# A change to a kernel

A Trainium2 kernel in raw Bass. Each change is traced through the code before it is run; then its result is given, and at the end why.

## The inputs

From the reference program:

~~~python
kernel_name = 'mk_macaron_d1_jaxref_r8_fdc018'
_drawn_inputs = setup_inputs
def setup_inputs(seed: int=0):
    np.random.seed(seed)
    _w = jnp.asarray
    def _L0_attn_setup():
        import jax, jax.numpy as jnp
        import numpy as np
        D_MODEL = 256
        N_HEADS = 16
        HEAD_DIM = D_MODEL // N_HEADS
        key = jax.random.key(seed)
        ks = jax.random.split(key, 5)
        b, l, d = (2, 256, D_MODEL)
        x = jax.random.normal(ks[0], (b, l, d), dtype=jnp.float32)
        s_qkv = 1.0 / np.sqrt(d)
        W_qkv = jax.random.uniform(ks[1], (3 * d, d), dtype=jnp.float32, minval=-s_qkv, maxval=s_qkv)
        b_qkv = jax.random.uniform(ks[2], (3 * d,), dtype=jnp.float32, minval=-s_qkv, maxval=s_qkv)
        W_out = jax.random.uniform(ks[3], (d, d), dtype=jnp.float32, minval=-s_qkv, maxval=s_qkv)
        b_out = jax.random.uniform(ks[4], (d,), dtype=jnp.float32, minval=-s_qkv, maxval=s_qkv)
        return {'x': x, 'W_qkv': W_qkv, 'b_qkv': b_qkv, 'W_out': W_out, 'b_out': b_out}
    _L0_attn_in = _L0_attn_setup()
    def _L0_ffn_setup():
        import jax, jax.numpy as jnp
        import numpy as np
        HIDDEN = 256
        N_EXPERTS = 8
        N_SHARED = 2
        TOP_K = 2
        MOE_FF = 176
        SHARED_FF = N_SHARED * MOE_FF
        SCALE = 2.5
        BATCH, SEQ = (2, 128)
        key = jax.random.key(seed)
        ks = jax.random.split(key, 8)
        s = 0.02
        return {'hidden_states': jax.random.normal(ks[0], (BATCH, SEQ, HIDDEN), jnp.float32), 'gate_w': jax.random.normal(ks[1], (N_EXPERTS, HIDDEN), jnp.float32) * s, 'shared_wg': jax.random.normal(ks[2], (SHARED_FF, HIDDEN), jnp.float32) * s, 'shared_wu': jax.random.normal(ks[3], (SHARED_FF, HIDDEN), jnp.float32) * s, 'shared_wd': jax.random.normal(ks[4], (HIDDEN, SHARED_FF), jnp.float32) * s, 'exp_wg': jax.random.normal(ks[5], (N_EXPERTS, MOE_FF, HIDDEN), jnp.float32) * s, 'exp_wu': jax.random.normal(ks[6], (N_EXPERTS, MOE_FF, HIDDEN), jnp.float32) * s, 'exp_wd': jax.random.normal(ks[7], (N_EXPERTS, HIDDEN, MOE_FF), jnp.float32) * s}
    _L0_ffn_in = _L0_ffn_setup()
    _d = {'L0_attn_x': _L0_attn_in['x'], 'L0_attn_W_qkv': _L0_attn_in['W_qkv'], 'L0_attn_b_qkv': _L0_attn_in['b_qkv'], 'L0_attn_W_out': _L0_attn_in['W_out'], 'L0_attn_b_out': _L0_attn_in['b_out'], 'L0_ffn_gate_w': _L0_ffn_in['gate_w'], 'L0_ffn_shared_wg': _L0_ffn_in['shared_wg'], 'L0_ffn_shared_wu': _L0_ffn_in['shared_wu'], 'L0_ffn_shared_wd': _L0_ffn_in['shared_wd'], 'L0_ffn_exp_wg': _L0_ffn_in['exp_wg'], 'L0_ffn_exp_wu': _L0_ffn_in['exp_wu'], 'L0_ffn_exp_wd': _L0_ffn_in['exp_wd']}
    _x0 = _d['L0_attn_x']
    _d['L0_attn_x'] = jax.random.normal(jax.random.fold_in(jax.random.key(seed), 1), (4, 1024, 256), dtype=_x0.dtype)
    del _x0
    return _d
def setup_inputs(seed=0):
    import zlib
    import numpy as np
    out = dict(_drawn_inputs(seed))
    spreads = {}
    factors = {'L0_ffn_shared_wg': 2.873,
     'L0_ffn_shared_wu': 2.839,
     'L0_ffn_shared_wd': 2.84,
     'L0_ffn_gate_w': 3.099,
     'L0_ffn_exp_wg': 2.689}
    for name, (base, spread) in spreads.items():
        noise = np.random.default_rng([zlib.crc32(name.encode()), seed]).standard_normal(out[name].shape)
        drawn = base * np.exp(spread * noise) if base else spread * noise
        out[name] = jnp.asarray(drawn.astype(out[name].dtype))
    for name, factor in factors.items():
        out[name] = (out[name] * factor).astype(out[name].dtype)
    return out
~~~

## The kernel

This version passes the check below. Parts that the changes do not touch are left out, as marked.

~~~python
from contextlib import ExitStack
import concourse.bass as bass
from concourse import mybir
ALU = mybir.AluOpType
ACT = mybir.ActivationFunctionType
AX = mybir.AxisListType
F32 = mybir.dt.float32
F32R = mybir.dt.float32r
BF16 = mybir.dt.bfloat16
I32 = mybir.dt.int32
U32 = mybir.dt.uint32
ds = bass.ds
P = 128
# ... lines 14 to 25 left out
def since(n, k):
    return not isinstance(n, int) or n >= k
def until(n, k, total):
    return not isinstance(n, int) or n + k < total
def half(n, k):
    return n // 2 if isinstance(n, int) else (n - k % 2) // 2
def semaphores(nc, stack, tag):
# ... lines 33 to 36 left out
    def sem(name):
        made.append(nc.alloc_semaphore(f"{tag}_{name}"))
        return made[-1]
    stack.callback(clear)
    return sem
class Shapes:
    def __init__(self, x, w_up, w_down, gate):
        self.B, self.L, self.D = x.shape
        self.T = self.B * self.L
        self.NT = self.T // P
        self.NC = self.D // P
        self.NU = w_up.shape[1]
        self.E = gate.shape[1]
# ... lines 50 to 70 stand in the diff
        W12 = sb("W12", [P, TOP_K, NT])
        slots_u = sb("slots_u", [P, TOP_K, NT], U32)
        tok_u = sb("tok_u", [P, NJ], U32)
        unit_i = sb("unit_i", [P, NJ], I32)
        X2 = X[:, :, :].rearrange("p t d -> p (t d)")
        MV2 = MV[:, :, :].rearrange("p t s -> p (t s)")
        NW = NT // 4
        assert NW <= NU <= NW + 2
        with ExitStack() as c1:
            sem = semaphores(nc, c1, f"{tag}1")
            def sb1(name, shape, dt=F32):
                return c1.enter_context(nc.sbuf_tensor(f"{tag}1_{name}", shape, dt))
            def ps1(name, shape):
                return c1.enter_context(nc.psum_tensor(f"{tag}1_{name}", shape, F32))
# ... lines 85 to 142 left out
            consts = sem("consts")
# ... lines 144 to 164 left out
            rows = sem("rows")
# ... lines 166 to 168 left out
            PRE = sb1("PRE", [P, E * NT])
            TOT = sb1("TOT", [P, E * NT])
            def down_parts(u):
                if u == 0:
# ... lines 173 to 179 stand in the diff
                return 3 * (u + 1) - (u >= 1)
            block = c1.enter_context(nc.Block())
            @block.sync
            def _(sp):
                sp.dma_start(GW[:, :, :], gate.rearrange("(c p) e -> p c e", p=P)).then_inc(gate_in, 16)
                def load_unit(u):
# ... lines 186 to 190 left out
                    for at, rows, dst in down_parts(u):
                        src = w_shared[at:at + rows, :] if u < NS else w_down[u - NS, at:at + rows, :]
                        sp.dma_start(stageD[0:rows, b, dst, :], src).then_inc(raw_in[b], 16)
# ... lines 194 to 200 left out
            def _(pool):
                nc.gpsimd.iota(prio_i[:, :], pattern=[[-1, E]], base=E, channel_multiplier=0).then_inc(consts, 1)
                nc.gpsimd.iota(row_i[:, :], pattern=[[1, P]], base=0, channel_multiplier=0).then_inc(consts, 1)
                nc.gpsimd.iota(par_i[:, :], pattern=[[0, 1]], base=0, channel_multiplier=1).then_inc(consts, 1)
                nc.gpsimd.memset(ones_b[:, :], 1.0).then_inc(consts, 1)
                nc.gpsimd.memset(ones_f[:, :], 1.0).then_inc(consts, 1)
                pool.wait_ge(consts, 5)
                nc.gpsimd.affine_select(out=lower_t[:, :], in_=ones_b[:, :], compare_op=ALU.is_gt, fill=0.0,
                                        base=0, pattern=[[1, P]], channel_multiplier=-1).then_inc(consts, 1)
                for u in range(NU):
# ... lines 211 to 216 left out
                    for _, rows, slot in down_parts(u):
                        if u < NS:
                            chunk = 2 if slot == 1 else u
                            hi, lo = WSh[0:rows, chunk, :], WSl[0:rows, chunk, :]
                        else:
                            wd = slice((u - NS) * D, (u - NS + 1) * D)
                            hi, lo = WDh[slot][:, wd], WDl[slot][:, wd]
# ... lines 224 to 226 left out
                for n in range(8):
# ... lines 228 to 231 left out
                    nc.gpsimd.tensor_tensor(TSEL[:, n % 2, :, 1, :], EQT[:, n % 2, :, :],
                                            tile_of[:, n * CH:(n + 1) * CH].unsqueeze(2).to_broadcast(shape),
                                            ALU.mult).then_inc(tile_ids, 1)
            @block.scalar
            def _(act):
                act.wait_ge(rstd_in, 1)
                nc.scalar.activation(RSTD[:, :], RSTD[:, :], ACT.Sqrt).then_inc(rstd_out, 1)
                def x_high(w, k, i):
# ... lines 240 to 242 left out
                    nc.scalar.activation(xh[:, k, :, i * P:(i + 1) * P],
                                         ps_x[i][:, 0:D].rearrange("p (c n) -> p c n", c=2),
                                         ACT.Copy).then_inc(xh_done, 1)
                def weights_high(u, b):
                    act.wait_ge(raw_in[b], raw_target(u, b))
                    nc.scalar.activation(WUh[:, :, ds(u * (2 * FF), 2 * FF)],
                                         stage[:, b, :].rearrange("p (c f) -> p c f", c=2),
                                         ACT.Copy).then_inc(weights_hi, 1)
# ... lines 251 to 288 left out
            def _(dve):
# ... lines 290 to 394 left out
                for n in range(8):
# ... lines 396 to 402 left out
                    nc.vector.tensor_tensor(RSEL[:, n % 2, :, :],
                                            row_f[:, :].unsqueeze(1).to_broadcast([P, CH, P]),
                                            RF[:, part].unsqueeze(2).to_broadcast([P, CH, P]),
                                            ALU.is_equal).then_inc(rows, 1)
# ... lines 407 to 411 left out
            def _(pe):
# ... lines 413 to 445 left out
                pe.wait_ge(consts, 6)
# ... lines 447 to 449 left out
                for n in range(8):
                    pe.wait_ge(rows, n + 1)
# ... lines 452 to 456 left out
                                                start=n == 0 and g == 0, stop=n == 7 and g == CH - 1)
                    last.then_inc(tok_done, 1)
        expert_stage(nc, tag, S, ident, WUh, WUl, WDh, WDl, tok_u, unit_i, xn_dram, y_dram)
        shared_stage(nc, tag, S, X, ST, MV, RSTD, W12, slots_u, ident, WUh, WUl, WSh, WSl, y_dram, out_dram)
# ... lines 461 to 467 stand in the diff
        def ps(name):
            return [c2.enter_context(nc.psum_tensor(f"{tag}2_{name}{i}", [P, 512], F32)) for i in range(2)]
        sem = semaphores(nc, c2, f"{tag}2")
# ... lines 471 to 481 stand in the diff
        xl_done = sem("xl_done")
        up_done = sem("up_done")
        silu_done = sem("silu_done")
        h_ready = sem("h_ready")
        hT_done = sem("hT_done")
        hh_done = sem("hh_done")
# ... lines 488 to 493 left out
        def _(pool):
            for j in range(NJ):
# ... lines 496 to 502 left out
        def _(sp):
# ... lines 504 to 506 left out
            for k in range(4):
                sp.wait_ge(y_out[k], 16 * (NJ // 4))
        @block.scalar
        def _(act):
            def y_copy(j, k):
# ... lines 512 to 514 left out
                nc.scalar.activation(YS[:, k, :], ps_y[k % 2][:, 0:D], ACT.Copy).then_inc(y_copied, 1)
            def x_high(j, k):
                act.wait_ge(xT_done, j + 1)
                if since(j, 2):
                    act.wait_ge(up_done, j - 1)
                nc.scalar.activation(xs[0][:, k % 2, :], ps_x[k % 2][:, 0:D], ACT.Copy).then_inc(xh_done, 1)
            def h_high(j, k):
# ... lines 522 to 528 stand in the diff
                    x_high(j + 1, (k + 1) % 4)
                act.wait_ge(up_done, j + 1)
                if since(j, 2):
                    act.wait_ge(h_ready, j - 1)
                nc.scalar.activation(SG[:, k % 2, :], ps_u[k % 2][:, 0:FF], ACT.Silu).then_inc(silu_done, 1)
                if since(j, 1):
                    h_high(j - 1, (k - 1) % 4)
                if since(j, 2):
                    y_copy(j - 2, (k - 2) % 4)
            h_high(NJ - 1, 3)
            y_copy(NJ - 2, 2)
# ... lines 540 to 553 stand in the diff
                if until(j, 1, NJ):
                    x_low(j + 1, (k + 1) % 4)
# ... lines 556 to 562 stand in the diff
            h_low(NJ - 1, 3)
        @block.tensor
        def _(pe):
            W_up, W_down = (WUh, WUl), (WDh, WDl)
            units = {}
            kept = [pe.alloc_register(f"{tag}_kept_unit{i}") for i in range(2)]
            def unit_of(j, k, turn=0):
                if turn == -1:
                    return bass.RuntimeValue.of_register_unchecked(kept[k - U], min_val=NS, max_val=NU - 1)
                if k not in units:
                    units[k] = pe.value_load(unit_i[0:1, ds(j, 1)], min_val=NS, max_val=NU - 1)
# ... lines 574 to 576 left out
            def transpose_x(j, k):
                pe.wait_ge(gathered[k % 4], 16 * (quarter(j, k % 4) + 1))
                for c in range(2):
                    last = nc.tensor.transpose(ps_x[k % 2][:, c * P:(c + 1) * P], XG[:, k % 4, c * P:(c + 1) * P],
                                               ident[:, :])
                last.then_inc(xT_done, 1)
            def up(j, k):
                unit = unit_of(j, k)
                pe.wait_ge(xl_done, j + 1)
                plan = split_passes(2)
                for i, (c, a, b) in enumerate(plan):
                    last = nc.tensor.matmul(ps_u[k % 2][:, 0:2 * FF], xs[a][:, k % 2, c * P:(c + 1) * P],
                                            W_up[b][:, c, ds(unit * (2 * FF), 2 * FF)],
# ... lines 590 to 600 stand in the diff
                unit = unit_of(j, k, turn)
                pe.wait_ge(hl_done, j + 1)
                if since(j, 2):
# ... lines 604 to 611 stand in the diff
            U = 12
            transpose_x(0, 0)
            for j, k in steps(pe, NJ, U):
                if k == 0:
                    units.clear()
                if until(j, 1, NJ):
# ... lines 618 to 623 left out
            transpose_h(NJ - 1, U - 1)
# ... lines 625 to 628 left out
def shared_stage(nc, tag, S, X, ST, MV, RSTD, W12, slots_u, ident, WUh, WUl, WSh, WSl, y_dram, out_dram):
    D, FF, NT, NS = S.D, S.FF, S.NT, S.NS
    HC = 3
    HF = NS * FF
    with ExitStack() as c3:
        def sb(name, shape, dt=F32):
            return c3.enter_context(nc.sbuf_tensor(f"{tag}3_{name}", shape, dt))
        def ps(name):
            return [c3.enter_context(nc.psum_tensor(f"{tag}3_{name}{i}", [P, 512], F32)) for i in range(2)]
        sem = semaphores(nc, c3, f"{tag}3")
        XN = sb("XN", [P, 4, D])
        xs = [sb("xh", [P, 2, D], F32R), sb("xl", [P, 2, D], F32R)]
        SG = sb("SG", [P, 2, FF])
        H = sb("H", [P, 2, HC * P])
        hs = [sb("hh", [P, 2, HC * P], F32R), sb("hl", [P, 2, HC * P], F32R)]
        YG = sb("YG", [P, 4, TOP_K, D])
        ST2 = ST[:, :, :].rearrange("p t s -> p (t s)")
        ps_x, ps_u, ps_h, ps_y = ps("ps_x"), ps("ps_u"), ps("ps_h"), ps("ps_y")
# ... lines 647 to 649 left out
        zeroed = sem("zeroed")
# ... lines 651 to 659 left out
        hh_done = sem("hh_done")
# ... lines 661 to 777 left out
        def _(pe):
# ... lines 779 to 803 left out
            def down(t, k):
# ... lines 805 to 808 left out
                for i, (c, a, b) in enumerate(plan):
                    rows = min(P, HF - c * P)
# ... lines 811 to 827 left out
def attention(nc, S, X, ST, MV, ident, w_qkv, b_qk, b_v, w_out, b_out):
    with ExitStack() as ctx:
        V = ctx.enter_context(nc.sbuf_tensor("V", [P, S.NT, S.HEADS, S.HD + 1], F32))
        qk_dram = nc.dram_tensor("qk_scratch", (S.B, S.G, 2, P, S.L), F32, kind="Internal").ap()
# ... lines 832 to 835 left out
def project_stage(nc, S, X, ST, MV, ident, w_qkv, b_qk, b_v, V, qk_dram, x_dram):
    D, NT, HD, HEADS, G, L = S.D, S.NT, S.HD, S.HEADS, S.G, S.L
    GF = D // G
    W = 4 * P
    assert G == 4
    NW = S.T // W
    with ExitStack() as c:
        def sb(name, shape, dt=F32):
            return c.enter_context(nc.sbuf_tensor(f"p_{name}", shape, dt))
        def ps(name, n=2):
            return [c.enter_context(nc.psum_tensor(f"p_{name}{i}", [P, 512], F32)) for i in range(n)]
        sem = semaphores(nc, c, "p")
# ... lines 848 to 929 left out
        def _(dve):
# ... lines 931 to 958 left out
            nc.vector.tensor_tensor(Wl[:, 0, :], WR[:, 0, :], Wh[:, 0, :].bitcast(F32),
                                    ALU.subtract).then_inc(weights, 1)
# ... lines 961 to 963 left out
            for w, k in steps(dve, NW, 2):
                for g in range(G):
# ... lines 966 to 971 left out
                    dve.wait_ge(qkh_done, G * w + g + 1)
                    nc.vector.scalar_tensor_tensor(QKl[:, g, :], ps_qk[g % 2][:, :], BQK[:, g:g + 1],
                                                   QKh[:, g, :].bitcast(F32), ALU.add,
                                                   ALU.subtract).then_inc(qkl_done, 1)
# ... lines 976 to 983 left out
        def _(pe):
# ... lines 985 to 996 left out
            for w, k in steps(pe, NW, 2):
                pe.wait_ge(xl_done, 4 * w + 4)
                for g in range(G):
                    if until(w, 1, NW):
                        transpose_x(w + 1, g)
                    if g >= 2 or since(w, 1):
                        pe.wait_ge(qkl_done, G * w + g - 1)
# ... lines 1004 to 1013 left out
def softmax_stage(nc, S, ident, V, ATT, qk_dram):
    D, NT, HD, HEADS, G, L = S.D, S.NT, S.HD, S.HEADS, S.G, S.L
    NG = S.B * G
    NQ = L // P
    W = 512
    GH = HEADS // G
    GF = D // G
    V1 = HD + 1
    R = 3 * HD
    RM = R + 2
    TILE = P // 2
    SCALE = float(HD) ** -0.5
    NEG = -1e30
    B_STEPS = [(hf, i) for hf in range(2) for i in range(4 * hf + 4)]
    NB = len(B_STEPS)
    DIAGONAL = [n for n, (hf, i) in enumerate(B_STEPS) if i >= 4 * hf]
    A_UNITS = []
    for i in range(NQ):
        for s in range(1 + i // 4):
            keys = min((i + 1) * P - s * W, W)
# ... lines 1034 to 1045 stand in the diff
    b_cost = [GH * (min(W, (hf + 1) * W - i * P)) for hf, i in B_STEPS]
    A_BESIDE = [[] for _ in B_STEPS]
    gone = 0
    for one in beside:
        step = next(n for n in range(NB) if gone * sum(b_cost) < sum(b_cost[:n + 1]) * sum(a_cost))
# ... lines 1051 to 1060 stand in the diff
        def ps(name, shape):
            return c.enter_context(nc.psum_tensor(f"s_{name}", shape, F32))
        sem = semaphores(nc, c, "s")
        def ring(name, n):
            return [sem(f"{name}{i}") for i in range(n)]
        QO = [sb(f"QO{i}", [P, 2, L], F32R) for i in range(4)]
        KO = [sb(f"KO{i}", [P, 2, L], F32R) for i in range(4)]
        VG = [sb(f"VG{i}", [P, NQ, GH * V1]) for i in range(4)]
        PR = sb("PR", [P, SLOTS, 2, W])
        MX = sb("MX", [P, 2, 2, NQ, 2])
        NM = sb("NM", [P, GH * NQ])
        NMh = sb("NMh", [GH * NQ, P], F32R)
# ... lines 1073 to 1098 stand in the diff
        masked = sem("masked")
        pv_done = sem("pv_done")
# ... lines 1101 to 1108 stand in the diff
        def _(sp):
            def load(g):
                k = g % 4
                if g >= 4:
                    sp.wait_ge(pv_done, NB * (g - 3))
                for part, (q, kk) in enumerate(((0, 0), (0, 1), (1, 0))):
                    for c in range(2):
                        rows = slice(c * TILE + part * HD, c * TILE + (part + 1) * HD)
                        keys = qk_dram[g // G, g % G, kk, GF:2 * GF, :].rearrange("(h e c) l -> c e h l", h=2, c=2)
                        sp.dma_start(KO[k][rows, :, :].bitcast(F32), keys[c]).then_inc(operands[k], 16)
                        queries = qk_dram[g // G, g % G, q, 0:GF, :].rearrange("(h e c) l -> c e h l", h=2, c=2)
                        sp.dma_start(QO[k][rows, :, :].bitcast(F32), queries[c]).then_inc(operands[k], 16)
# ... lines 1121 to 1127 stand in the diff
                        sp.dma_start(QO[k][row:row + 1, :, :].bitcast(F32),
                                     src[c * 2 * NQ:(c + 1) * 2 * NQ, :].bitcast(F32)).then_inc(max_rows[k], 16)
            for g in range(4):
                sp.wait_ge(ones, 2 * g + 2)
                load(g)
            place_max(0)
            for g in range(NG):
                if g + 1 < NG:
                    place_max(g + 1)
                if g + 4 < NG:
                    load(g + 4)
        @block.gpsimd
# ... lines 1140 to 1148 stand in the diff
                batch = V2[:, ds(g // G * NQ, NQ), g % G * GH * V1:(g % G + 1) * GH * V1]
                nc.gpsimd.tensor_copy(VG[g % 4][:, :, :], batch).then_inc(values, 1)
            for g in range(3):
                prepare(g)
            for g in range(NG):
                k = g % 4
                for n in range(NB):
                    if n in DIAGONAL:
                        for pair in range(2):
                            u = 2 * n + pair
                            pool.wait_ge(exp_done, GH * NB * g + 2 * u + 2)
                            tile = PR[:, u % SLOTS, :, 0:P]
                            nc.gpsimd.affine_select(out=tile, in_=tile, compare_op=ALU.is_ge, fill=0.0, base=0,
                                                    pattern=[[0, 2], [1, P]], channel_multiplier=-1)\
                                .then_inc(masked, 1)
                    if n == 3 and until(g, 3, NG):
                        prepare(g + 3)
        @block.scalar
        def _(act):
            def max_high(g, k):
                act.wait_ge(maxT_done, g + 1)
# ... lines 1170 to 1181 stand in the diff
                    lo = max(0, i * P - hf * W)
                    for h in range(GH):
                        u = GH * n + h
                        act.wait_ge(b_done[u % 2], GH // 2 * NB * g + u // 2 + 1)
                        if h == 0 and (n >= SLOTS // 2 or since(g, 1)):
                            act.wait_ge(pv_done, NB * g + n + 1 - SLOTS // 2)
                        nc.scalar.activation(PR[:, u // 2 % SLOTS, u % 2, 0:W - lo], ps_b[u % RING][:, lo:W], ACT.Exp,
                                             scale=SCALE).then_inc(exp_done, 1)
                    if n == 4:
                        copy_output(g, 0)
                    if n == MAX_T and until(g, 1, NG):
# ... lines 1193 to 1195 left out
        def _(dve):
            for k in range(4):
                for c in range(2):
                    rows = slice(c * TILE + 32, (c + 1) * TILE)
                    nc.vector.memset(KO[k][rows, :, :].bitcast(F32), 1.0).then_inc(ones, 1)
            nc.vector.memset(ps_o[:, :], 0.0)
            nc.vector.memset(MX[:, :, :, :, :], -3e38).then_inc(presets, 1)
            dve.wait_ge(presets, 1)
            def a_units(g, units):
                for v in units:
                    i, s, hp, heads, keys = A_UNITS[v]
                    if v == 0 and since(g, 1):
# ... lines 1208 to 1255 stand in the diff
            def a_units(g, k, units):
# ... lines 1257 to 1272 stand in the diff
                            rows = slice(c * TILE, c * TILE + R)
                            last = nc.tensor.matmul(banks[c][:, at:at + keys], QO[k][rows, hp, i * P:(i + 1) * P],
                                                    KO[k][rows, hp, s * W:s * W + keys], start=not diagonal,
                                                    stop=True, skip_group_check=True)
# ... lines 1277 to 1300 stand in the diff
                if n == 0:
                    pe.wait_ge(values, g + 1)
                if i == 0 and (n > 0 or since(g, 1)):
                    pe.wait_ge(o_copied, 2 * g + hf)
                pe.wait_ge(exp_done, GH * NB * g + GH * (n + 1))
                if n in DIAGONAL:
                    pe.wait_ge(masked, 2 * len(DIAGONAL) * g + 2 * DIAGONAL.index(n) + 2)
                for h in range(GH):
                    last = nc.tensor.matmul(ps_o[32 * h:32 * h + V1, lo:W], VG[k][:, i, h * V1:(h + 1) * V1],
                                            PR[:, (2 * n + h // 2) % SLOTS, h % 2, 0:W - lo],
# ... lines 1311 to 1330 stand in the diff
            a_units(1, 1, range(AHEAD))
# ... lines 1332 to 1349 stand in the diff
                pv_step(g, k, NB - 1)
            turn_output(NG - 1, 1)
def output_stage(nc, S, X, ST, ident, w_out, b_out, x_dram):
    D, NT = S.D, S.NT
    with ExitStack() as c:
        def sb(name, shape, dt=F32):
            return c.enter_context(nc.sbuf_tensor(f"o_{name}", shape, dt))
        def ps(name):
            return [c.enter_context(nc.psum_tensor(f"o_{name}{i}", [P, 512], F32)) for i in range(4)]
        sem = semaphores(nc, c, "o")
# ... lines 1360 to 1365 left out
        ps_x, ps_y = ps("ps_x"), ps("ps_y")
# ... lines 1367 to 1399 left out
        def _(act):
            def fix_rows(t, k):
                if since(t, 4):
                    act.wait_ge(xT_done, t - 3)
                nc.scalar.activation(AT[:, k, :], X2[:, ds(t * D, D)], ACT.Copy).then_inc(row_ready, 1)
            def x_high(t, k):
# ... lines 1406 to 1408 left out
                nc.scalar.activation(xs[0][:, k, :], ps_x[k][:, 0:D], ACT.Copy).then_inc(xh_done, 1)
# ... lines 1410 to 1465 left out
def macaron(nc, x, w_up, w_down, w_shared, gate, w_qkv, b_qk, b_v, w_out, b_out, out):
    S = Shapes(x, w_up, w_down, gate)
    x_rows = x.rearrange("b l d -> (b l) d")
    out_rows = out.rearrange("b l d -> (b l) d")
    with ExitStack() as ctx:
        xn_dram = nc.dram_tensor("xn_scratch", (S.T, S.D), F32, kind="Internal").ap()
        y_dram = nc.dram_tensor("y_scratch", (S.NJ * P, S.D), F32, kind="Internal").ap()
        X = ctx.enter_context(nc.sbuf_tensor("X", [P, S.NT, S.D], F32))
        ST = ctx.enter_context(nc.sbuf_tensor("ST", [P, S.NT, 6], F32))
        MV = ctx.enter_context(nc.sbuf_tensor("MV", [P, S.NT, 2], F32))
        ident = ctx.enter_context(nc.sbuf_tensor("ident", [P, P], F32))
# ... lines 1477 to 1481 left out
        ident_done = nc.alloc_semaphore("ident_done")
        with nc.Block() as block:
# ... lines 1484 to 1496 left out
            def _(pool):
                nc.gpsimd.memset(ident[:, :], 0.0).then_inc(ident_done, 1)
                pool.wait_ge(ident_done, 1)
                nc.gpsimd.affine_select(out=ident[:, :], in_=ident[:, :], compare_op=ALU.not_equal, fill=1.0,
                                        base=0, pattern=[[-1, P]], channel_multiplier=1).then_inc(ident_done, 1)
# ... lines 1502 to 1505 left out
def kernel(**inputs):
# ... lines 1507 to 1530 left out
    for name, v in laid.items():
        arrays[f"in_{name}"] = np.ascontiguousarray(v)
        args.append(nc.dram_tensor(f"in_{name}", v.shape, mybir.dt.from_np(v.dtype), kind="ExternalInput").ap())
    shape = a["attn_x"].shape
    args.append(nc.dram_tensor("out", shape, F32, kind="ExternalOutput").ap())
# ... lines 1536 to 1538 left out
~~~

## The check

Each version is built for the chip and then run in the instruction-level simulator with its race detector on. The run must end, and the outputs must be finite and agree with the reference within bounds. A version can fail by a data race, a semaphore race, a deadlock, NaN or inf, wrong values, a read of memory that it has not written, or a refusal by the build. The simulator fills memory that was never written with NaN and refuses most reads of bytes that still belong to an earlier tile.

## Change 1, to the kernel above

~~~diff
--- before.py
+++ after.py
@@ -50,21 +50,21 @@
         self.NS = self.NU - self.E
         self.FF = w_up.shape[2] // 2
         self.NJ = self.T * TOP_K // P + self.E
-        self.TAIL = self.FF - P
+        self.FH = self.FF // 2
         self.HD = 16
         self.HEADS = self.D // self.HD
         self.G = self.HEADS // 4
-        assert self.NS == 2 and self.NC == 2 and 0 < self.TAIL < P and self.NT % 4 == 0 and self.NJ % 4 == 0
+        assert self.NS == 2 and self.NC == 2 and 2 * self.FH == self.FF and P // 2 < self.FH <= P and self.NT % 4 == 0 and self.NJ % 4 == 0
 def feed_forward(nc, tag, S, X, ST, MV, ident, w_up, w_down, w_shared, gate, xn_dram, y_dram, out_dram):
-    D, NT, NU, NS, FF, E, NJ, TAIL = S.D, S.NT, S.NU, S.NS, S.FF, S.E, S.NJ, S.TAIL
+    D, NT, NU, NS, FF, E, NJ, FH = S.D, S.NT, S.NU, S.NS, S.FF, S.E, S.NJ, S.FH
     NG = NT * TOP_K
     with ExitStack() as ctx:
         def sb(name, shape, dt=F32):
             return ctx.enter_context(nc.sbuf_tensor(f"{tag}_{name}", shape, dt))
         WUh = sb("WUh", [P, 2, NU * 2 * FF], F32R)
         WUl = sb("WUl", [P, 2, NU * 2 * FF], F32R)
-        WDh = [sb("WDh0", [P, E * D], F32R), sb("WDh1", [TAIL, E * D], F32R)]
-        WDl = [sb("WDl0", [P, E * D], F32R), sb("WDl1", [TAIL, E * D], F32R)]
+        WDh = [sb(f"WDh{c}", [FH, E * D], F32R) for c in range(2)]
+        WDl = [sb(f"WDl{c}", [FH, E * D], F32R) for c in range(2)]
         WSh = sb("WSh", [P, 3, D], F32R)
         WSl = sb("WSl", [P, 3, D], F32R)
         RSTD = sb("RSTD", [P, NT])
@@ -173,7 +173,7 @@
                     return [(0, P, 0), (2 * P, NS * FF - 2 * P, 1)]
                 if u == 1:
                     return [(P, P, 0)]
-                return [(0, P, 0), (P, TAIL, 1)]
+                return [(0, FH, 0), (FH, FH, 1)]
             def raw_target(u, b):
                 return 48 * (half(u, b) + 1) - 16 * b
             def hi_target(u):
@@ -461,7 +461,7 @@
 def split_passes(n_chunks):
     return [(c, a, b) for c in range(n_chunks) for a, b in ((0, 0), (0, 1), (1, 0))]
 def expert_stage(nc, tag, S, ident, WUh, WUl, WDh, WDl, tok_u, unit_i, xn_dram, y_dram):
-    D, FF, NU, NS, NJ, TAIL = S.D, S.FF, S.NU, S.NS, S.NJ, S.TAIL
+    D, FF, NU, NS, NJ, FH = S.D, S.FF, S.NU, S.NS, S.NJ, S.FH
     with ExitStack() as c2:
         def sb(name, shape, dt=F32):
             return c2.enter_context(nc.sbuf_tensor(f"{tag}2_{name}", shape, dt))
@@ -471,11 +471,10 @@
         XG = sb("XG", [P, 4, D])
         xs = [sb("xh", [P, 2, D], F32R), sb("xl", [P, 2, D], F32R)]
         SG = sb("SG", [P, 2, FF])
-        H = sb("H", [P, 2, 2 * P])
-        hs = [sb("hh", [P, 2, 2 * P], F32R), sb("hl", [P, 2, 2 * P], F32R)]
+        H = sb("H", [P, 2, FF])
+        hs = [sb("hh", [FH, 2, 2 * P], F32R), sb("hl", [FH, 2, 2 * P], F32R)]
         YS = sb("YS", [P, 4, D])
         ps_x, ps_u, ps_h, ps_y = ps("ps_x"), ps("ps_u"), ps("ps_h"), ps("ps_y")
-        zeroed = sem("zeroed")
         gathered = [sem(f"gathered{i}") for i in range(4)]
         xT_done = sem("xT_done")
         xh_done = sem("xh_done")
@@ -522,7 +521,7 @@
                 act.wait_ge(hT_done, j + 1)
                 if since(j, 2):
                     act.wait_ge(y_done, j - 1)
-                nc.scalar.activation(hs[0][:, k % 2, :], ps_h[k % 2][:, 0:2 * P], ACT.Copy).then_inc(hh_done, 1)
+                nc.scalar.activation(hs[0][:, k % 2, :], ps_h[k % 2][0:FH, 0:2 * P], ACT.Copy).then_inc(hh_done, 1)
             x_high(0, 0)
             for j, k in steps(act, NJ, 4):
                 if until(j, 1, NJ):
@@ -540,14 +539,13 @@
             y_copy(NJ - 1, 3)
         @block.vector
         def _(dve):
-            nc.vector.memset(H[:, :, FF:2 * P], 0.0).then_inc(zeroed, 1)
             def x_low(j, k):
                 dve.wait_ge(xh_done, j + 1)
                 nc.vector.tensor_tensor(xs[1][:, k % 2, :], ps_x[k % 2][:, 0:D],
                                         xs[0][:, k % 2, :].bitcast(F32), ALU.subtract).then_inc(xl_done, 1)
             def h_low(j, k):
                 dve.wait_ge(hh_done, j + 1)
-                nc.vector.tensor_tensor(hs[1][:, k % 2, :], ps_h[k % 2][:, 0:2 * P],
+                nc.vector.tensor_tensor(hs[1][:, k % 2, :], ps_h[k % 2][0:FH, 0:2 * P],
                                         hs[0][:, k % 2, :].bitcast(F32), ALU.subtract).then_inc(hl_done, 1)
             x_low(0, 0)
             for j, k in steps(dve, NJ, 4):
@@ -556,7 +554,7 @@
                 dve.wait_ge(silu_done, j + 1)
                 if since(j, 2):
                     dve.wait_ge(hT_done, j - 1)
-                nc.vector.tensor_tensor(H[:, k % 2, 0:FF], SG[:, k % 2, :], ps_u[k % 2][:, FF:2 * FF],
+                nc.vector.tensor_tensor(H[:, k % 2, :], SG[:, k % 2, :], ps_u[k % 2][:, FF:2 * FF],
                                         ALU.mult).then_inc(h_ready, 1)
                 if since(j, 1):
                     h_low(j - 1, (k - 1) % 4)
@@ -590,11 +588,9 @@
                                             start=i == 0, stop=i == len(plan) - 1)
                 last.then_inc(up_done, 1)
             def transpose_h(j, k):
-                if isinstance(j, int) and j == 0:
-                    pe.wait_ge(zeroed, 1)
                 pe.wait_ge(h_ready, j + 1)
                 for c in range(2):
-                    last = nc.tensor.transpose(ps_h[k % 2][:, c * P:(c + 1) * P], H[:, k % 2, c * P:(c + 1) * P],
+                    last = nc.tensor.transpose(ps_h[k % 2][0:FH, c * P:(c + 1) * P], H[:, k % 2, c * FH:(c + 1) * FH],
                                                ident[:, :])
                 last.then_inc(hT_done, 1)
             def down(j, k, turn=0):
@@ -604,8 +600,7 @@
                     pe.wait_ge(y_copied, j - 1)
                 plan = split_passes(2)
                 for i, (c, a, b) in enumerate(plan):
-                    rows = P if c == 0 else TAIL
-                    last = nc.tensor.matmul(ps_y[k % 2][:, 0:D], hs[a][0:rows, k % 2, c * P:(c + 1) * P],
+                    last = nc.tensor.matmul(ps_y[k % 2][:, 0:D], hs[a][:, k % 2, c * P:(c + 1) * P],
                                             W_down[b][c][:, ds((unit - NS) * D, D)],
                                             start=i == 0, stop=i == len(plan) - 1)
                 last.then_inc(y_done, 1)
@@ -1034,12 +1029,12 @@
             wide = min(W // keys, 2)
             A_UNITS += [(i, s, hp, wide, keys) for hp in range(0, 2, wide)]
     RING = 3
-    while len(A_UNITS) % RING:
+    HALVES = 2
+    while (len(A_UNITS) + HALVES + 1) % 2:
         at = max(n for n, unit in enumerate(A_UNITS) if unit[3] > 1)
-        i, s, h, heads, keys = A_UNITS[at]
-        A_UNITS[at:at + 1] = [(i, s, h, 1, keys), (i, s, h + 1, heads - 1, keys)]
+        i, s, hp, heads, keys = A_UNITS[at]
+        A_UNITS[at:at + 1] = [(i, s, hp, 1, keys), (i, s, hp + 1, heads - 1, keys)]
     NA = len(A_UNITS)
-    NA2 = 2 * NA
     a_cost = [heads * keys + 64 for _, _, _, heads, keys in A_UNITS]
     AHEAD = next(v for v in range(NA) if sum(a_cost[:v]) * 3 >= sum(a_cost))
     beside = [(1, v) for v in range(AHEAD, NA)] + [(2, v) for v in range(AHEAD)]
@@ -1051,10 +1046,37 @@
         A_BESIDE[step].append(one)
         gone += a_cost[one[1]]
     MAX_T = 1 + max(n for n in range(NB) if (1, NA - 1) in A_BESIDE[n])
+    OUT_T = MAX_T - 1
+    USES = []
+    for n in range(NB):
+        beside = [("a",) + one for one in A_BESIDE[n]]
+        USES += beside[:1]
+        if n == 1:
+            USES.append(("out", -1, 1))
+        if n == OUT_T:
+            USES.append(("out", 0, 0))
+        if n == MAX_T:
+            USES.append(("max", 1, 0))
+        USES += beside[1:]
+    NU = len(USES)
+    FIRST = NA + 1 + AHEAD
+    def slot_use(g, what, ahead, index=0):
+        at = USES.index((what, ahead, index))
+        if not isinstance(g, int):
+            return FIRST - 1 + NU * g + at, (FIRST - 1 + at) % 2
+        q = FIRST + sum(0 <= n + use[1] < NG for n in range(g + 1) for use in USES[:at if n == g else NU])
+        return q, q % 2
+    def slot_of_a(g, v):
+        if isinstance(g, int) and g * NA + v < NA + AHEAD:
+            q = v + g * (NA + 1)
+            return q, q % 2
+        ahead = 1 if v >= AHEAD else 2
+        return slot_use(g - ahead, "a", ahead, v)
     SLOTS = 6
     LOAD = 12 * 16
     PLACE = 4 * 16
-    assert GH == 4 and D // G == 64 and GH * NB % RING == 0 and NB * 2 % SLOTS == 0 and MAX_T < NB
+    assert GH == 4 and D // G == 64 and GH * NB % RING == 0 and NB * 2 % SLOTS == 0 and MAX_T < NB and NU % 2 == 0
+    assert all(len(A_BESIDE[n]) <= GH for n in (1, OUT_T, MAX_T))
     with ExitStack() as c:
         def sb(name, shape, dt=F32):
             return c.enter_context(nc.sbuf_tensor(f"s_{name}", shape, dt))
@@ -1073,26 +1095,26 @@
         NMl = sb("NMl", [GH * NQ, P], F32R)
         OS = sb("OS", [P, W])
         RC = sb("RC", [P, 4, GH])
-        identb = sb("identb", [P, P], BF16)
-        zero_b = sb("zero_b", [P, GH, P], BF16)
-        neg = sb("neg", [P, GH, P], BF16)
-        ps_a = [ps(f"ps_a{i}", [P, W]) for i in range(RING)]
+        identb = sb("identb", [P, 2, P], BF16)
+        zero_b = sb("zero_b", [P, 2, P], BF16)
+        low = sb("low", [P, 2, P], BF16)
+        neg = sb("neg", [P, 2, P], BF16)
+        ps_a = [ps(f"ps_a{i}", [P, 2, W]) for i in range(2)]
         ps_b = [ps(f"ps_b{i}", [P, W]) for i in range(RING)]
         ps_o = ps("ps_o", [P, W])
-        ps_t = ps("ps_t", [P, W])
         ATT2 = ATT[:, :, :].rearrange("p t d -> p (t d)")
         V2 = V[:, :, :, :].rearrange("p t h e -> p t (h e)")
         consts = sem("consts")
+        halves = sem("halves")
         presets = sem("presets")
         ones = sem("ones")
         values = sem("values")
         operands = ring("operands", 4)
         a_done = ring("a_done", 2)
-        a_read = sem("a_read")
+        slot_read = sem("slot_read")
         max_ready = sem("max_ready")
         maxT_done = sem("maxT_done")
         maxh_done = sem("maxh_done")
-        maxl_done = sem("maxl_done")
         max_rows = ring("max_rows", 4)
         b_done = ring("b_done", 2)
         exp_done = sem("exp_done")
@@ -1101,8 +1123,11 @@
         o_copied = sem("o_copied")
         oT_done = sem("oT_done")
         recip = sem("recip")
-        att_done = sem("att_done")
         block = c.enter_context(nc.Block())
+        def max_slot(g):
+            return (NA, NA % 2) if isinstance(g, int) and g == 0 else slot_use(g - 1, "max", 1)
+        def out_slot(g, hf):
+            return slot_use(g + hf, "out", -hf, hf)
         def turn(g, k, back):
             return g - back, (k - back) % 4
         @block.sync
@@ -1121,7 +1146,7 @@
             def place_max(g):
                 k = g % 4
                 sp.wait_ge(maxh_done, g + 1)
-                sp.wait_ge(maxl_done, g + 1)
+                sp.wait_ge(slot_read, max_slot(g)[0] + 1)
                 for r, src in enumerate((NMh, NMl)):
                     for c in range(2):
                         row = c * TILE + R + r
@@ -1140,9 +1165,11 @@
         def _(pool):
             nc.gpsimd.memset(zero_b[:, :, :], 0.0).then_inc(consts, 1)
             pool.wait_ge(consts, 1)
-            nc.gpsimd.affine_select(out=neg[:, :, :], in_=zero_b[:, :, :], compare_op=ALU.is_ge, fill=NEG, base=0,
-                                    pattern=[[0, GH], [-1, P]], channel_multiplier=1).then_inc(consts, 1)
-            nc.gpsimd.tensor_copy(identb[:, :], ident[:, :]).then_inc(consts, 1)
+            nc.gpsimd.memset(identb[:, :, :], 0.0).then_inc(consts, 1)
+            for out, base in ((neg, 0), (low, -TILE)):
+                nc.gpsimd.affine_select(out=out[:, :, :], in_=zero_b[:, :, :], compare_op=ALU.is_ge, fill=NEG,
+                                        base=base, pattern=[[0, 2], [-1, P]],
+                                        channel_multiplier=1).then_inc(consts, 1)
             def prepare(g):
                 if g >= 4:
                     pool.wait_ge(pv_done, NB * (g - 3))
@@ -1170,12 +1197,19 @@
                 if since(g, 1):
                     p, pk = turn(g, k, 1)
                     act.wait_ge(max_rows[pk], PLACE * (quarter(p, pk) + 1))
-                nc.scalar.activation(NMh[:, :], ps_t[0:GH * NQ, 0:P], ACT.Copy).then_inc(maxh_done, 1)
+                nc.scalar.activation(NMh[:, :], ps_a[max_slot(g)[1]][0:GH * NQ, 0, 0:P],
+                                     ACT.Copy).then_inc(maxh_done, 1)
             def copy_output(g, hf):
                 act.wait_ge(pv_done, NB * g + (4 if hf == 0 else NB))
                 if hf == 1 or since(g, 1):
                     act.wait_ge(oT_done, 2 * g + hf)
                 nc.scalar.activation(OS[:, :], ps_o[:, :], ACT.Copy).then_inc(o_copied, 1)
+            act.wait_ge(consts, 4)
+            for c in range(2):
+                rows, other = slice(c * TILE, (c + 1) * TILE), slice((1 - c) * TILE, (2 - c) * TILE)
+                nc.scalar.activation(identb[rows, c, :], ident[rows, :], ACT.Copy).then_inc(halves, 1)
+                nc.scalar.activation(identb[rows, 1 - c, other], ident[rows, rows], ACT.Copy).then_inc(halves, 1)
+            nc.scalar.activation(neg[TILE:P, :, :], low[TILE:P, :, :], ACT.Copy).then_inc(halves, 1)
             max_high(0, 0)
             for g, k in steps(act, NG, 4):
                 for n, (hf, i) in enumerate(B_STEPS):
@@ -1208,48 +1242,53 @@
                         dve.wait_ge(max_ready, g)
                     for c in range(2):
                         dve.wait_ge(a_done[c], NA * g + v + 1)
-                        scores = ps_a[(2 * v + c) % RING][:, 0:heads * keys].rearrange("p (h n) -> p h n", h=heads)
-                        nc.vector.tensor_reduce(MX[:, c, hp:hp + heads, i, s], scores, AX.X,
-                                                ALU.max).then_inc(a_read, 1)
+                    _, slot = slot_of_a(g, v)
+                    scores = ps_a[slot][:, :, 0:heads * keys].rearrange("p c (h n) -> p c h n", h=heads)
+                    nc.vector.tensor_reduce(MX[:, :, hp:hp + heads, i, s], scores, AX.X,
+                                            ALU.max).then_inc(slot_read, 1)
             def combine(g):
-                dve.wait_ge(a_read, NA2 * (g + 1))
+                dve.wait_ge(slot_read, slot_of_a(g, NA - 1)[0] + 1)
                 if since(g, 1):
                     dve.wait_ge(maxT_done, g)
                 nc.vector.tensor_reduce(NM[:, :], MX[:, :, :, :, :].rearrange("p c h i s -> p (c h i) s"), AX.X,
                                         ALU.max, negate=True).then_inc(max_ready, 1)
             def max_low(g):
                 dve.wait_ge(maxh_done, g + 1)
-                nc.vector.tensor_tensor(NMl[:, :], ps_t[0:GH * NQ, 0:P], NMh[:, :].bitcast(F32),
-                                        ALU.subtract).then_inc(maxl_done, 1)
+                nc.vector.tensor_tensor(NMl[:, :], ps_a[max_slot(g)[1]][0:GH * NQ, 0, 0:P], NMh[:, :].bitcast(F32),
+                                        ALU.subtract).then_inc(slot_read, 1)
             def normalise(g, k, hf):
-                turned = ps_t[:, :].rearrange("p (j h r) -> p j h r", j=4, h=GH)
+                q, slot = out_slot(g, hf)
+                turned = ps_a[slot][:, 0, :].rearrange("p (j h r) -> p j h r", j=4, h=GH)
                 dve.wait_ge(oT_done, 2 * g + hf + 1)
-                if hf == 1 or since(g, 1):
-                    dve.wait_ge(att_done, 2 * g + hf)
+                dve.wait_ge(slot_read, q)
                 nc.vector.reciprocal(RC[:, :, :], turned[:, :, :, HD]).then_inc(recip, 1)
                 dve.wait_ge(recip, 2 * g + hf + 1)
                 half_rows = ATT2[:, ds((quarter(g, k) * NQ + 4 * hf) * D, 4 * D)].rearrange("p (j d) -> p j d", j=4)
                 nc.vector.tensor_tensor(
                     half_rows[:, :, k * GF:(k + 1) * GF].rearrange("p j (h e) -> p j h e", h=GH),
                     turned[:, :, :, 0:HD], RC[:, :, :].unsqueeze(3).to_broadcast([P, 4, GH, HD]),
-                    ALU.mult).then_inc(att_done, 1)
+                    ALU.mult).then_inc(slot_read, 1)
+            def a_beside(g, groups, v):
+                if until(g, groups, NG):
+                    a_units(g + groups, [v])
+                    if v == NA - 1:
+                        combine(g + 1)
             a_units(0, range(NA))
             combine(0)
             max_low(0)
             a_units(1, range(AHEAD))
             for g, k in steps(dve, NG, 4):
                 for n in range(NB):
-                    for groups, v in A_BESIDE[n]:
-                        if until(g, groups, NG):
-                            a_units(g + groups, [v])
-                            if v == NA - 1:
-                                combine(g + 1)
+                    for groups, v in A_BESIDE[n][:1]:
+                        a_beside(g, groups, v)
                     if n == 1 and since(g, 1):
                         normalise(*turn(g, k, 1), 1)
-                    if n == MAX_T - 1:
+                    if n == OUT_T:
                         normalise(g, k, 0)
                     if n == MAX_T and until(g, 1, NG):
                         max_low(g + 1)
+                    for groups, v in A_BESIDE[n][1:]:
+                        a_beside(g, groups, v)
             normalise(NG - 1, 3, 1)
         @block.tensor
         def _(pe):
@@ -1257,16 +1296,20 @@
                 for v in units:
                     i, s, hp0, heads, keys = A_UNITS[v]
                     diagonal = s == i // 4
-                    banks = [ps_a[(2 * v + c) % RING] for c in range(2)]
+                    q, slot = slot_of_a(g, v)
+                    banks = [ps_a[slot][:, c, :] for c in range(2)]
                     if v == 0:
                         pe.wait_ge(operands[k], LOAD * (quarter(g, k) + 1))
-                    if v >= 1 or since(g, 1):
-                        pe.wait_ge(a_read, NA2 * g + 2 * v + 2 - RING)
+                    if not isinstance(g, int) or q >= 2:
+                        pe.wait_ge(slot_read, q - 1)
                     if diagonal:
-                        for c in range(2):
-                            scores = banks[c][:, 0:heads * keys].rearrange("p (h n) -> p h n", h=heads)
-                            nc.tensor.matmul(scores[:, :, keys - P:keys], identb[:, :], neg[:, 0:heads, :],
-                                             start=True, stop=False, skip_group_check=True)
+                        for j in range(2):
+                            for c in range(2):
+                                rows = slice(c * TILE, (c + 1) * TILE)
+                                scores = banks[c][:, 0:heads * keys].rearrange("p (h n) -> p h n", h=heads)
+                                nc.tensor.matmul(scores[:, :, keys - P + j * TILE:keys], identb[rows, j, :],
+                                                 neg[rows, 0:heads, 0:P - j * TILE],
+                                                 start=j == 0, stop=False, skip_group_check=True)
                     for hp in range(hp0, hp0 + heads):
                         at = (hp - hp0) * keys
                         for c in range(2):
@@ -1277,24 +1320,23 @@
                             if hp == hp0 + heads - 1:
                                 last.then_inc(a_done[c], 1)
             def turn_max(g):
+                q, slot = max_slot(g)
                 pe.wait_ge(max_ready, g + 1)
-                if since(g, 1):
-                    pe.wait_ge(att_done, 2 * g - 1)
-                nc.tensor.transpose(ps_t[0:GH * NQ, 0:P], NM[:, :], ident[:, :]).then_inc(maxT_done, 1)
-            def b_pair(g, k, n, hp):
+                pe.wait_ge(slot_read, q - 1)
+                nc.tensor.transpose(ps_a[slot][0:GH * NQ, 0, 0:P], NM[:, :], ident[:, :]).then_inc(maxT_done, 1)
+            def b_unit(g, k, n, h):
                 hf, i = B_STEPS[n]
                 lo = max(0, i * P - hf * W)
-                u = GH * n + 2 * hp
+                u = GH * n + h
                 if u == 0:
                     pe.wait_ge(operands[k], LOAD * (quarter(g, k) + 1))
                     pe.wait_ge(max_rows[k], PLACE * (quarter(g, k) + 1))
-                if u >= 2 or since(g, 1):
-                    pe.wait_ge(exp_done, GH * NB * g + u + 2 - RING)
-                for c in range(2):
-                    rows = slice(c * TILE, c * TILE + RM)
-                    nc.tensor.matmul(ps_b[(u + c) % RING][:, lo:W], KO[k][rows, hp, i * P:(i + 1) * P],
-                                     QO[k][rows, hp, hf * W + lo:(hf + 1) * W],
-                                     start=True, stop=True).then_inc(b_done[c], 1)
+                if u >= RING or since(g, 1):
+                    pe.wait_ge(exp_done, GH * NB * g + u + 1 - RING)
+                rows = slice(h % 2 * TILE, h % 2 * TILE + RM)
+                nc.tensor.matmul(ps_b[u % RING][:, lo:W], KO[k][rows, h // 2, i * P:(i + 1) * P],
+                                 QO[k][rows, h // 2, hf * W + lo:(hf + 1) * W],
+                                 start=True, stop=True).then_inc(b_done[h % 2], 1)
             def pv_step(g, k, n):
                 hf, i = B_STEPS[n]
                 lo = max(0, i * P - hf * W)
@@ -1311,20 +1353,15 @@
                                             start=i == 0, stop=i == 4 * hf + 3, skip_group_check=True)
                 last.then_inc(pv_done, 1)
             def turn_output(g, hf):
+                q, slot = out_slot(g, hf)
                 pe.wait_ge(o_copied, 2 * g + hf + 1)
-                if hf == 1:
-                    if until(g, 1, NG):
-                        pe.wait_ge(maxl_done, g + 2)
-                    else:
-                        pe.wait_ge(att_done, 2 * g + 1)
-                elif since(g, 1):
-                    pe.wait_ge(att_done, 2 * g)
-                else:
-                    pe.wait_ge(maxl_done, 1)
+                pe.wait_ge(slot_read, q - 1)
                 for j in range(4):
-                    last = nc.tensor.transpose(ps_t[:, j * P:(j + 1) * P], OS[:, j * P:(j + 1) * P], ident[:, :])
+                    last = nc.tensor.transpose(ps_a[slot][:, 0, j * P:(j + 1) * P], OS[:, j * P:(j + 1) * P],
+                                               ident[:, :])
                 last.then_inc(oT_done, 1)
-            pe.wait_ge(consts, 3)
+            pe.wait_ge(consts, 4)
+            pe.wait_ge(halves, 5)
             pe.wait_ge(presets, 1)
             a_units(0, 0, range(NA))
             turn_max(0)
@@ -1332,18 +1369,18 @@
             for g, k in steps(pe, NG, 4):
                 for n in range(NB):
                     turns = list(A_BESIDE[n])
-                    for hp in range(2):
-                        b_pair(g, k, n, hp)
-                        if hp == 1:
-                            if n >= 1:
-                                pv_step(g, k, n - 1)
+                    for h in range(GH):
+                        b_unit(g, k, n, h)
+                        if h == 1:
                             if n == 1 and since(g, 1):
                                 turn_output(g - 1, 1)
-                            if n == MAX_T - 1:
+                            if n == OUT_T:
                                 turn_output(g, 0)
                             if n == MAX_T and until(g, 1, NG):
                                 turn_max(g + 1)
-                        for _ in range(-(-len(turns) // (2 - hp))):
+                        if h == GH - 1 and n >= 1:
+                            pv_step(g, k, n - 1)
+                        for _ in range(-(-len(turns) // (GH - h))):
                             groups, v = turns.pop(0)
                             if until(g, groups, NG):
                                 a_units(g + groups, (k + groups) % 4, [v])
~~~

### Trace

**Step 1. Inventory.**
- Shapes, `feed_forward`: `TAIL` becomes `FH` = 88; `WDh`/`WDl` become two [88, E*D] tensors; `down_parts` gives rows 0–87 and 88–175.
- `expert_stage`: `H` is [P, 2, 176], `hs` starts as [88, 2, 256], `zeroed` goes, transposes and down matmuls use 88 rows.
- Softmax tables: new unit split, `USES`, `slot_use`, `slot_of_a`, `OUT_T`.
- Softmax memory: `ps_a` is 2 × [P, 2, W], `ps_t` goes, `identb`/`neg`/`low`/`zero_b` get two planes.
- Semaphores: `halves` and `slot_read` replace `a_read`, `maxl_done` and `att_done`.
- SP: `place_max` waits on `slot_read`. Pool: new mask constants. ACT: five half copies, `max_high` source.
- DVE: one reduce over both banks, new order. PE: split mask, `b_unit`, moved turns.

**Step 2. Is any row of the expert down product lost or unwritten?** Each transpose takes `H[:, k%2, c*88:(c+1)*88]`, [128, 88], to `ps_h[0:88, c*P:(c+1)*P]`. `h_high` and `h_low` fill 88×256, all of `hs`. The matmul has K = 88 on both operands, and chunk c meets w_down rows 88c..88c+87. `H[:, k%2, :]` is written over all 176 columns, so the removed memset and its wait guard no bytes. The load still issues two parts per expert. The splitting instructions are partly left out; the printed `WDh[slot][:, wd]` and the 88 staged rows agree.

**Step 3. Unit table by hand.** NQ = 8 gives 1+1+2+2+3+3+4+4 = 20 units. 20+2+1 is odd, so (i=5, s=1) is split: NA = 21. Costs total 10560; the prefix of seven is 3520, so AHEAD = 7. B costs total 18432. Placement: n0 {7,8,9}, n1 {10,11}, n2 {12}, n3 {13}, n4 {14,15}, n5 {16,17}, n6 {18,19}, n7 {20, next 0, 1}, n8 {2,3}, n9 {4,5}, n10 {6}. MAX_T = 8 and OUT_T = 7. USES has 21+3 = 24 entries, even. The list lengths at n = 1, 7, 8 are 2, 3, 2, all ≤ 4. Both asserts hold.

**Step 4. Does PE issue uses in the order numbered?** Prologue: q 0–20, max 21, then group 1 units 22–28; FIRST = 29. At n=1, h=0 takes ceil(2/4)=1 unit (10), h=1 runs `turn_output(g-1,1)`, then unit 11: the USES order. At n=7: unit 20, out 0, then next 0, next 1. At n=8: next 2, max, next 3. DVE runs `[:1]`, the turn, `[1:]`: the same order. Group 0 has 23 uses because `out,-1` does not exist, so groups 1 to 14 start at FIRST+24g-1, matching the symbolic formula; even NU keeps the parity. For the last group the sum drops uses with n+ahead ≥ 16, as `until` does; `out_slot(15,1)` counts n = 16 and finds no earlier valid use there. The body of `steps` is left out; symbolic trips rely on its peeling, as `since` and `until` do.

**Step 5. Can a bank be overwritten while read?** Use q waits for `slot_read >= q-1`, meaning use q-2 was read. Every use adds exactly one: the reduce, `max_low`, or the last instruction of `normalise`. All come from DVE, whose queue is strict FIFO. For the max use ACT also reads the bank, but `max_low` waits for `maxh_done`, so its increment covers that read. `max_low(0)` brings the count to 22; `place_max(0)` waits for 21+1. `NMl` is rewritten only after `maxh_done`, behind `max_rows`, which counts all four DMAs of the previous group. RC: `slot_read >= q` includes the previous `normalise` multiply, closing the role of `att_done`.

**Step 6. Could the moved turns lock up?** Use max+2 is unit 4 at n=9, h=0. It needs `max_low`, hence `max_high`, which ACT reaches after the n=8 exps. PE has issued all four n=8 products and `pv_step(7)` by then; the n=8 exp needs only pv count 12g+6. `turn_output(g-1,1)` now precedes `pv_step(0)`, but beside its `slot_read` wait it needs only the previous group's copy. That call falls in left-out lines; its own wait is pv 12g of finished groups. `combine(g+1)` needs `maxT_done >= g+1`, from the previous turn. No cycle appears.

**Step 7. `b_unit`.** Unit u waits for 48g+u-2 exps, so exp u-3 on the same bank is finished. 48 % 3 = 0 keeps bank numbers across groups. `b_done[h%2]` matches ACT's `u%2`. `pv_step(n-1)` after h=3 waits for exps already fed.

**Step 8. Is the split mask the right triangle?** c=0, j=0: rows 0–63 give m<64 the value NEG where n>m. j=1: `identb[0:64,1,64:128]` sends k to m=k+64, and columns shifted by 64 get NEG where n'>m-64. c=1 uses `low` in `neg[64:128]`, NEG where n>p-64: j=0 sends p=64+m to m, and j=1 keeps m=p. Both halves are exact; m≥64 has nothing to mask in the first 64 keys. The start flag is only on j=0, and it clears the bank's bits. j=1 adds to columns already written. The QK matmul without start adds there and overwrites elsewhere, as the Trainium skill's page on PSUM describes.

**Step 9. Are the mask constants written first?** Pool increments `consts` to 4: zero_b, identb zero, neg, low. ACT waits for 4, then makes 2+2+1 = 5 `halves` increments; PE waits for both. The copies of `ident[rows, rows]` keep input and output on the same partitions.

**Step 10. PSUM rules.** Banks: 2×2 + 3 + 1 = 8, exactly full. Within a use, bank c receives only row tile c, so the two row tiles never meet in one bank; the Trainium skill's PSUM page makes that collision an error. Full-array transposes into bank 0 follow a DVE-read wait. Each matmul stays within 512 columns of one bank. The reduce spans two banks in one read; the skill's page on advanced engine details allows this on TRN2. Its output `MX[:, :, hp:hp+heads, i, s]` is [P, 2, heads], matching the input. Mask constants shrink from 2304 to 2048 bytes per partition, so SBUF does not grow there.

**Step 11. Weighing.** No fault is found. The riskiest new access is PE writing `ps_a[slot]` shared by scores, max and output turns; `pe.wait_ge(slot_read, q - 1)` with the matching order of step 4 closes it. Residual doubt lies in left-out `steps` and in the group check on unflagged transposes in banks that earlier held mask groups. The forecast is a pass.

Verdict before the run: it passes the check (chance of passing: 84 in 100).

### Result

The version passed the check. It also gave the right result on a Trainium2 chip.

## Why change 1 passed

A near version failed with a data race:

~~~text
RaceCondition: Serialization hazard (Pool instruction with Q7 core 4 reading SBUF partitions 64-79 then Pool instruction with Q7 core 0 reading SBUF partitions 64-79): the earlier instruction is Pool instruction #195 and engine Pool is only synchronized with Pool instructions through #190 when the current instruction issues; two Q7 cores both reading, or both writing, the same 16 SBUF partitions at the same time can corrupt data and hang the Pool engine (seen on trn2 hardware). Make the Pool engine wait for the earlier instruction's completion before it issues the current one.
Earlier instruction:
[cut]
~~~

From that version to this one:

~~~diff
--- before.py
+++ after.py
@@ -1106,4 +1106,5 @@
         V2 = V[:, :, :, :].rearrange("p t h e -> p t (h e)")
         consts = sem("consts")
+        halves = sem("halves")
         presets = sem("presets")
         ones = sem("ones")
@@ -1165,15 +1166,9 @@
             nc.gpsimd.memset(zero_b[:, :, :], 0.0).then_inc(consts, 1)
             pool.wait_ge(consts, 1)
-            for c in range(2):
-                rows = slice(c * TILE, (c + 1) * TILE)
-                nc.gpsimd.affine_select(out=(neg if c == 0 else low)[:, :, :], in_=zero_b[:, :, :],
-                                        compare_op=ALU.is_ge, fill=NEG, base=-c * TILE,
-                                        pattern=[[0, 2], [-1, P]], channel_multiplier=1).then_inc(consts, 1)
-                nc.gpsimd.tensor_copy(identb[rows, c, :], ident[rows, :]).then_inc(consts, 1)
-                nc.gpsimd.memset(identb[rows, 1 - c, c * TILE:(c + 1) * TILE], 0.0).then_inc(consts, 1)
-                nc.gpsimd.tensor_copy(identb[rows, 1 - c, (1 - c) * TILE:(2 - c) * TILE],
-                                      ident[rows, c * TILE:(c + 1) * TILE]).then_inc(consts, 1)
-            pool.wait_ge(consts, 9)
-            nc.gpsimd.tensor_copy(neg[TILE:P, :, :], low[TILE:P, :, :]).then_inc(consts, 1)
+            nc.gpsimd.memset(identb[:, :, :], 0.0).then_inc(consts, 1)
+            for out, base in ((neg, 0), (low, -TILE)):
+                nc.gpsimd.affine_select(out=out[:, :, :], in_=zero_b[:, :, :], compare_op=ALU.is_ge, fill=NEG,
+                                        base=base, pattern=[[0, 2], [-1, P]],
+                                        channel_multiplier=1).then_inc(consts, 1)
             def prepare(g):
                 if g >= 4:
@@ -1210,4 +1205,10 @@
                     act.wait_ge(oT_done, 2 * g + hf)
                 nc.scalar.activation(OS[:, :], ps_o[:, :], ACT.Copy).then_inc(o_copied, 1)
+            act.wait_ge(consts, 4)
+            for c in range(2):
+                rows, other = slice(c * TILE, (c + 1) * TILE), slice((1 - c) * TILE, (2 - c) * TILE)
+                nc.scalar.activation(identb[rows, c, :], ident[rows, :], ACT.Copy).then_inc(halves, 1)
+                nc.scalar.activation(identb[rows, 1 - c, other], ident[rows, rows], ACT.Copy).then_inc(halves, 1)
+            nc.scalar.activation(neg[TILE:P, :, :], low[TILE:P, :, :], ACT.Copy).then_inc(halves, 1)
             max_high(0, 0)
             for g, k in steps(act, NG, 4):
@@ -1360,5 +1361,6 @@
                                                ident[:, :])
                 last.then_inc(oT_done, 1)
-            pe.wait_ge(consts, 10)
+            pe.wait_ge(consts, 4)
+            pe.wait_ge(halves, 5)
             pe.wait_ge(presets, 1)
             a_units(0, 0, range(NA))
~~~

The version holds most narrowly where each 128-row mask and identity is split into 64-row halves. Any copy that starts at partition 64 must stay off Pool while full-height Pool work may still run.

Here Pool only runs full-height instructions such as `nc.gpsimd.memset(identb[:, :, :], 0.0)` and the two `affine_select` calls. ACT makes the halves after `act.wait_ge(consts, 4)`, and PE waits on `pe.wait_ge(halves, 5)`.

The near version did the copies on Pool. In its c = 1 trip a full-height `affine_select` into `low` was followed, with no wait between, by `nc.gpsimd.tensor_copy(identb[rows, c, :], ident[rows, :])` with rows 64–127. Core 4 of the first reads partitions 64–79. The Q7 cores are counted from the operand's start, so core 0 of the second reads the same ones. That is likely the reported pair: counting from the memset of `zero_b` as #190, the `affine_select` is #195.

The deciding rule is in the message: two Q7 cores must not read, or write, the same 16 partitions at once. The Trainium skill's GPSIMD page adds that consecutive Pool instructions are no barrier between cores. `pool.wait_ge(consts, 9)` came only before the last copy.

The trace in hindsight. The forecast was right. Steps 4 and 5 decided it: the 24-entry use order, recounted with `NA` = 21, `AHEAD` = 7 and `FIRST` = 29, and the wait `slot_read >= q-1` on a two-slot ring. Step 9 checked the constants' counts, 4 and 5, and the partitions of the ACT copies, but never asked how Pool's cores map onto half-height operands, the fault of the near version. Steps 4 and 6 rested on the left-out `steps` body and the left-out second `copy_output` call. The run settles the doubt in step 11 about the group check, and the chip run gave the right result as well.

To carry over. To carry over, when constants are split into partition halves, check every Pool instruction whose operand starts above partition 0 against its unwaited Pool neighbours: its Q7 cores are counted from that start, so two cores can meet on the same 16 partitions unless a completion wait or an explicit drain separates them or another engine does the copy.
